# A change to a kernel

A Trainium2 kernel in raw Bass. Each change is traced through the code before it is run; then its result is given, and at the end why.

## The inputs

From the reference program:

~~~python
kernel_name = 'mk_gnn_preln_d2_gnn_r32_10fe89'
~~~

The reference program's inputs, by name, type and shape:

~~~text
x: float32 [50000, 128]
src: int32 [50000]
dst: int32 [50000]
edge_attr_64: float32 [50000, 64]
L0_gnn_Wq: float32 [128, 128]
L0_gnn_bq: float32 [128]
L0_gnn_Wk: float32 [128, 128]
L0_gnn_bk: float32 [128]
L0_gnn_Wv: float32 [128, 128]
L0_gnn_bv: float32 [128]
L0_gnn_Wskip: float32 [128, 128]
L0_gnn_bskip: float32 [128]
L1_gnn_W_kernel: float32 [128, 256]
L1_gnn_W_bias: float32 [256]
L1_gnn_We_kernel: float32 [64, 128]
L1_gnn_We_bias: float32 [128]
~~~

## The kernel

This version passes the check below. Parts that the changes do not touch are left out, as marked.

~~~python
from contextlib import ExitStack
import numpy as np
import concourse.bass as bass
from concourse import mybir
from concourse.alu_op_type import AluOpType as ALU
F32 = mybir.dt.float32
BF16 = mybir.dt.bfloat16
I32 = mybir.dt.int32
ACT = mybir.ActivationFunctionType
AX_X = mybir.AxisListType.X
N, D, E, HEADS, DE = 50000, 128, 50000, 4, 64
CH = D // HEADS
NODES = 100
TILES = N // NODES
WIN = 128
B = 10
BATCHES = TILES // B
PAIRS = B // 2
BH = B * HEADS
EPS = 1e-5
BIG = 3.0e38
SCALE = 1.0 / float(np.sqrt(CH))
ROWS = 125
EROWS = E // ROWS
TG = TILES // ROWS
RSQRT_BITS = float(0x5F3759DF)
NEWTON = 3
N_IDX, N_SEG, N_STAT, N_TILE, N_MID, N_FIN = 4, 3, 5 + 3 * NEWTON, 3 * PAIRS, 4, 4 * PAIRS
N_OUT = 3 * PAIRS
class Batch:
    def __init__(self, off, i=None):
        self.off, self.i = off, i
    def plus(self, n):
        return Batch(self.off + n, self.i)
    @property
    def par(self):
        return self.off % 2
    @property
    def known(self):
        return self.i is None
    def count(self, per, n):
        return self.off * per + n if self.known else self.i * (2 * per) + (self.off * per + n)
    def half(self, per, n):
        return (self.off // 2) * per + n if self.known else self.i * per + ((self.off // 2) * per + n)
def wait(eng, sem, value):
    if isinstance(value, int) and value <= 0:
        return
    eng.wait_ge(sem, value)
def pairs_ahead(k, j):
    return k.plus(j // PAIRS), j % PAIRS
def exists(k):
    return not k.known or 0 <= k.off < BATCHES
def steps(eng, body, first, last):
    inner = first + 3
    rounds = (last - 2 - inner) // 2
    for n in range(first, inner):
        body(Batch(n))
    with eng.Fori(0, rounds) as i:
        for n in (inner, inner + 1):
            body(Batch(n, i))
    for n in range(inner + 2 * rounds, last + 1):
        body(Batch(n))
def build(nc, x, edges, ea, Wq, bq, Wk, bk, Wv, bv, Ws, bs, W1, b1, We, be, out):
    x1 = nc.dram_tensor("x1_rows", (N, D), F32, kind="Internal").ap()
    starts_dram = nc.dram_tensor("window_starts", (TG, ROWS), I32, kind="Internal").ap()
    with ExitStack() as ctx:
        def sb(name, shape, dt=F32):
            return ctx.enter_context(nc.sbuf_tensor("sb_" + name, shape, dt))
        def bank(name):
            return ctx.enter_context(nc.psum_tensor("ps_" + name, [128, 512], F32))
        def sem(name):
            return ctx.enter_context(nc.semaphore(name))
# ... lines 73 to 112 left out
        xn = sb("xn", [NODES, 2, B, D])
        xs = sb("xs", [128, 2, B, D])
        st = sb("st", [128, 2, 2 * B, 6])
        ssum = sb("ssum", [128, 2 * B])
        sdif = sb("sdif", [128, 2 * B])
        svar = sb("svar", [128, 2 * B])
        sd2 = sb("sd2", [128, 2 * B])
        sv2 = sb("sv2", [128, 2 * B])
        var = sb("var", [128, 2 * B])
        guess = sb("guess", [128, 2, 2 * B], I32)
        nwt = sb("nwt", [128, 2, 2 * B])
        rstd = sb("rstd", [128, 2, 2 * B])
        shift = sb("shift", [128, 2, 2 * B])
# ... lines 126 to 128 left out
        qkv = sb("qkv", [128, 2, B, 3 * D])
# ... lines 130 to 135 left out
        xsk = sb("xsk", [NODES, 2, B, D])
        den = sb("den", [NODES, 2, HEADS])
        rden = sb("rden", [NODES, 2, HEADS])
        att = sb("att", [NODES, 2, D])
        xo = sb("xo", [NODES, 2, B, D])
        eaw = sb("eaw", [128, 2, B, 128])
        aggT = sb("aggT", [128, 2, 3, NODES])
        yself = sb("yself", [NODES, 2, D])
        deg = sb("deg", [NODES, 2, 1])
# ... lines 145 to 160 left out
        class Layer:
            def __init__(self, n):
                def s(name):
                    return sem(f"L{n}_{name}")
                self.win = [s("win_loaded0"), s("win_loaded1")]
                self.xn = [s("nodes_loaded0"), s("nodes_loaded1")]
                self.ea = [s("edge_feat_loaded0"), s("edge_feat_loaded1")]
                self.gat = [s("gathered0"), s("gathered1")]
                self.stored = [s("stored0"), s("stored1")]
                self.idx = s("idx_step")
                self.turned_idx = s("idx_turned")
                self.cols = s("gather_cols_ready")
                self.member = s("member_built")
                self.stat = s("stat_step")
                self.seg = s("segment_step")
                self.spread = s("rows_spread")
                self.shift = s("shift_ready")
                self.relu = s("relu_done")
                self.hT = s("h_turned")
                self.hT_sb = s("h_turned_copied")
                self.mT = s("member_turned")
                self.mT_sb = s("member_turned_copied")
                self.qkv = s("qkv_ready")
                self.qkv_sb = s("qkv_copied")
                self.dv = s("skip_and_qe_ready")
                self.tile = s("tile_step")
                self.aT = s("alpha_turned")
                self.maxT = s("max_turned")
                self.mid = s("mid_step")
                self.exp = s("exp_done")
                self.agg = s("agg_ready")
                self.fin = s("fin_step")
        L0, L1 = Layer(0), Layer(1)
# ... lines 194 to 196 left out
        def _(sp):
# ... lines 198 to 218 left out
            def windows(k):
                p = k.par
                wait(sp, L0.idx, k.plus(-2).count(N_IDX, 2))
                sp.wait_ge(starts_in, 16)
                for t in range(B):
                    start = sp.value_load(starts[0:1, bass.ds(k.count(B, t), 1)], min_val=0, max_val=E - WIN)
                    sp.dma_start(rows_i[t:t + 1, p, :],
                                 edges[bass.ds(start, WIN), :].rearrange("(o e) two -> o (e two)", o=1)
                                 ).then_inc(L0.win[p], 16)
            def features(k):
                p = k.par
                wait(sp, L1.agg, k.plus(-2).count(B, B))
                sp.wait_ge(starts_in, 16)
                for t in range(B):
                    start = sp.value_load(starts[0:1, bass.ds(k.count(B, t), 1)], min_val=0, max_val=E - WIN)
                    sp.dma_start(eaw[:, p, t, 0:DE], ea[bass.ds(start, WIN), :]).then_inc(L1.ea[p], 16)
            def nodes(L, k, table):
                p = k.par
                wait(sp, L.tile, k.plus(-2).count(N_TILE, N_TILE))
                wait(sp, L.relu, k.plus(-2).count(2 * B, 2 * B))
                rows = table[bass.ds(k.count(B * NODES, 0), B * NODES), :]
                sp.dma_start(xn[:, p, :, :], rows.rearrange("(t n) d -> n t d", n=NODES)).then_inc(L.xn[p], 16)
            def store(L, k, table, done_sem, per):
                p = k.par
                sp.wait_ge(done_sem, k.count(per, per))
                rows = table[bass.ds(k.count(B * NODES, 0), B * NODES), :]
                sp.dma_start(rows.rearrange("(t n) d -> n t d", n=NODES), xo[:, p, :, :]).then_inc(L.stored[p], 16)
            def step(L, table, to, done, per, k):
                if exists(k.plus(1)):
                    nodes(L, k.plus(1), table)
                    if L is L1:
                        features(k.plus(1))
                if L is L0 and exists(k.plus(3)):
                    windows(k.plus(3))
                if exists(k.plus(-1)):
                    store(L, k.plus(-1), to, done, per)
# ... lines 255 to 259 left out
            for p in range(2):
                sp.wait_ge(L0.stored[p], 16 * (BATCHES // 2))
            nodes(L1, Batch(0), x1)
            features(Batch(0))
# ... lines 264 to 267 left out
        def _(pool):
            pool.memset(ones[:], 1.0).then_inc(const_made, 1)
            pool.memset(ident[:], 0.0).then_inc(const_made, 1)
            pool.memset(rep[:], 0.0).then_inc(const_made, 1)
            pool.iota(iota[:], pattern=[[1, NODES]], base=0, channel_multiplier=0,
                      allow_small_or_imprecise_dtypes=True).then_inc(const_made, 1)
            pool.iota(n0tab[:], pattern=[[B * NODES, BATCHES]], base=0, channel_multiplier=NODES,
                      allow_small_or_imprecise_dtypes=True).then_inc(const_made, 1)
            pool.iota(thr[:], pattern=[[ROWS * NODES, TG]], base=0, channel_multiplier=NODES,
                      allow_small_or_imprecise_dtypes=True).then_inc(const_made, 1)
            pool.wait_ge(const_made, 6)
            pool.affine_select(out=ident[:], in_=ident[:], compare_op=ALU.not_equal, fill=1.0, base=0,
                               pattern=[[-1, 128]], channel_multiplier=1).then_inc(const_made, 1)
            pool.affine_select(out=rep[:].rearrange("p (t h) -> p t h", h=HEADS),
                               in_=rep[:].rearrange("p (t h) -> p t h", h=HEADS),
                               compare_op=ALU.not_equal, fill=1.0, base=0,
                               pattern=[[-1, B], [0, HEADS]], channel_multiplier=1).then_inc(const_made, 1)
            pool.wait_ge(search, 4)
            for g in range(TG):
                pool.indirect_dma_start(out=row_e[:, g, :], out_offset=None, in_=dst_rows,
                                        in_offset=bass.IndirectOffsetOnAxis(ap=row_i[:, g:g + 1], axis=0)
                                        ).then_inc(rows_gather, 16)
            def gathers(L, k, table):
                p = k.par
                pool.wait_ge(L.cols, k.count(1, 1))
                for t in range(B):
                    if t % 2 == 0:
                        wait(pool, L.relu, k.plus(-2).count(2 * B, 2 * t + 4))
                        pool.wait_ge(const_made, 8)
                    pool.indirect_dma_start(out=xs[:, p, t, :], out_offset=None, in_=table,
                                            in_offset=bass.IndirectOffsetOnAxis(ap=src_idx[:, p, t:t + 1], axis=0)
                                            ).then_inc(L.gat[p], 16)
            steps(pool, lambda k: gathers(L0, k, x), 0, BATCHES - 1)
            for p in range(2):
                pool.wait_ge(L0.stored[p], 16 * (BATCHES // 2))
            steps(pool, lambda k: gathers(L1, k, x1), 0, BATCHES - 1)
        @block.vector
        def _(dve):
# ... lines 306 to 309 left out
            dve.memset(bmsg[:], 0.0).then_inc(zeroed, 1)
            dve.memset(st[:], 0.0).then_inc(zeroed, 1)
            dve.memset(hT[:], 0.0).then_inc(zeroed, 1)
            dve.memset(alpha[:], 0.0).then_inc(zeroed, 1)
# ... lines 314 to 321 left out
            for g in range(TG):
                ins = dve.tensor_scalar(cmp1[:, g, :], ps_misc[0:ROWS, 0:EROWS], thr[:, g:g + 1], None, ALU.is_lt)
            ins.then_inc(search, 1)
            dve.wait_ge(search, 2)
            dve.tensor_reduce(cnt1[:], cmp1[:], AX_X, ALU.add).then_inc(search, 1)
            dve.wait_ge(search, 3)
            dve.tensor_scalar(row_f[:], cnt1[:], -1.0, 0.0, ALU.add, ALU.max)
            dve.tensor_scalar(row_i[:], cnt1[:], -1.0, 0.0, ALU.add, ALU.max).then_inc(search, 1)
            dve.wait_ge(rows_gather, 16 * TG)
            for g in range(TG):
                ins = dve.tensor_scalar(cmp2[:, g, :], row_e[:, g, 1::2], thr[:, g:g + 1], None, ALU.is_lt)
            ins.then_inc(search, 1)
            dve.wait_ge(search, 5)
            dve.tensor_reduce(cnt2[:], cmp2[:], AX_X, ALU.add).then_inc(search, 1)
            dve.wait_ge(search, 6)
            dve.scalar_tensor_tensor(lo_f[:], row_f[:], float(ROWS), cnt2[:], ALU.mult, ALU.add).then_inc(search, 1)
            dve.wait_ge(search, 7)
            dve.tensor_scalar(st_f[:], lo_f[:], float(E - WIN), None, ALU.min).then_inc(search, 1)
            dve.wait_ge(starts_turned, 1)
            dve.tensor_copy(st_i[:], ps_misc[0:TG, 0:ROWS]).then_inc(search, 1)
# ... lines 342 to 344 left out
            dve.wait_ge(bias_step, 1)
            dve.tensor_tensor(bres[:, 0, :], flat, bpart[:, 0, :], ALU.subtract).then_inc(bias_step, 1)
            dve.wait_ge(bias_step, 2)
            dve.tensor_copy(bpart[:, 1, :], bres[:, 0, :]).then_inc(bias_step, 1)
            dve.wait_ge(bias_step, 3)
            dve.tensor_tensor(bres[:, 1, :], bres[:, 0, :], bpart[:, 1, :], ALU.subtract).then_inc(bias_step, 1)
            dve.wait_ge(bias_step, 4)
            dve.tensor_copy(bpart[:, 2, :], bres[:, 1, :]).then_inc(bias_step, 1)
            dve.tensor_tensor(bmsg[:, 0:D], brow[:, 5, :], berow[:], ALU.add).then_inc(bias_step, 1)
            dve.memset(bmsg[:, D:D + 1], 1.0).then_inc(bias_step, 1)
            dve.tensor_copy(w1m[:, 0:D], w1[:, D:2 * D]).then_inc(bias_step, 1)
            def idx_rows(k):
                p = k.par
                dve.wait_ge(L0.win[p], k.half(16 * B, 16 * B))
                wait(dve, L0.turned_idx, k.plus(-2).count(1, 1))
                wait(dve, L0.spread, k.plus(-2).count(1, 1))
                pairs = rows_i[:, p, :].rearrange("b (e two) -> b e two", two=2)
                dve.tensor_copy(rows_f[:, p, 0, :], pairs[:, :, 0]).then_inc(L0.idx, 1)
                dve.tensor_scalar(rows_f[:, p, 1, :], pairs[:, :, 1], n0tab[:, bass.ds(k.count(1, 0), 1)], None,
                                  ALU.subtract).then_inc(L0.idx, 1)
            def idx_cols(k):
                dve.wait_ge(L0.turned_idx, k.count(1, 1))
                cols = bass.ds(k.count(B, 0), B)
                dve.tensor_copy(src_all[:, cols], ps_misc[:, 0:B]).then_inc(L0.idx, 1)
                dve.tensor_copy(drel_all[:, cols], ps_misc[:, B:2 * B]).then_inc(L0.idx, 1)
            def gather_cols(L, k):
                dve.wait_ge(L0.idx, k.count(N_IDX, 3))
                wait(dve, L.gat[k.par], k.half(16 * B, 0))
                dve.tensor_copy(src_idx[:, k.par, :], src_all[:, bass.ds(k.count(B, 0), B)]).then_inc(L.cols, 1)
            def segment_mask(k):
                p = k.par
                dve.wait_ge(L0.spread, k.count(1, 1))
                wait(dve, L0.seg, k.plus(-1).count(N_SEG, N_SEG))
                dve.tensor_copy(drep[:], ps_misc[0:BH, 0:WIN]).then_inc(L0.seg, 1)
                dve.wait_ge(L0.seg, k.count(N_SEG, 1))
                dve.tensor_tensor(dne[:], drep[:, 1:WIN], drep[:, 0:WIN - 1], ALU.not_equal).then_inc(L0.seg, 1)
                dve.wait_ge(L0.seg, k.count(N_SEG, 2))
                dve.tensor_scalar(segm[:, p, 1:WIN], dne[:], -BIG, None, ALU.mult).then_inc(L0.seg, 1)
            def members(L, k, used_sem, used):
                p = k.par
                dve.wait_ge(L0.idx, k.count(N_IDX, 4))
                wait(dve, used_sem, used)
                dve.tensor_tensor(member[:, p, :, :], drel_all[:, bass.ds(k.count(B, 0), B)].unsqueeze(2).to_broadcast([128, B, NODES]),
                                  iota[:].unsqueeze(1).to_broadcast([128, B, NODES]), ALU.is_equal
                                  ).then_inc(L.member, 1)
            def stats(L, k):
                p = k.par
                dve.wait_ge(L.xn[p], k.half(16, 16))
                dve.wait_ge(L.gat[p], k.half(16 * B, 16 * B))
                wait(dve, L.stat, k.plus(-1).count(N_STAT, N_STAT))
                for t in range(B):
                    dve.bn_stats(st[0:NODES, p, t, :], xn[:, p, t, :])
                    ins = dve.bn_stats(st[:, p, B + t, :], xs[:, p, t, :])
                ins.then_inc(L.stat, 1)
                dve.wait_ge(L.stat, k.count(N_STAT, 1))
                wait(dve, L.shift, k.plus(-1).count(1, 1))
                dve.tensor_tensor(ssum[:], st[:, p, :, 1], st[:, p, :, 4], ALU.add)
                dve.tensor_tensor(sdif[:], st[:, p, :, 1], st[:, p, :, 4], ALU.subtract)
                dve.tensor_tensor(svar[:], st[:, p, :, 2], st[:, p, :, 5], ALU.add).then_inc(L.stat, 1)
                dve.wait_ge(L.stat, k.count(N_STAT, 2))
                dve.scalar_tensor_tensor(sd2[:], sdif[:], 0.25, sdif[:], ALU.mult, ALU.mult)
                dve.tensor_scalar(sv2[:], svar[:], 1.0 / D, EPS, ALU.mult, ALU.add).then_inc(L.stat, 1)
                dve.wait_ge(L.stat, k.count(N_STAT, 3))
                dve.tensor_tensor(var[:], sd2[:], sv2[:], ALU.add).then_inc(L.stat, 1)
                dve.wait_ge(L.stat, k.count(N_STAT, 4))
                dve.tensor_scalar(guess[:, 0, :], var[:].bitcast(I32), -0.5, RSQRT_BITS, ALU.mult, ALU.add
                                  ).then_inc(L.stat, 1)
                for n in range(NEWTON):
                    y = guess[:, n % 2, :].bitcast(F32)
                    y_new = guess[:, (n + 1) % 2, :].bitcast(F32) if n < NEWTON - 1 else rstd[:, p, :]
                    dve.wait_ge(L.stat, k.count(N_STAT, 5 + 3 * n))
                    dve.tensor_tensor(nwt[:, 0, :], y, y, ALU.mult).then_inc(L.stat, 1)
                    dve.wait_ge(L.stat, k.count(N_STAT, 6 + 3 * n))
                    dve.scalar_tensor_tensor(nwt[:, 1, :], nwt[:, 0, :], -0.5, var[:], ALU.mult, ALU.mult
                                             ).then_inc(L.stat, 1)
                    dve.wait_ge(L.stat, k.count(N_STAT, 7 + 3 * n))
                    if n == NEWTON - 1:
                        wait(dve, L.relu, k.plus(-2).count(2 * B, 2 * B))
                    dve.scalar_tensor_tensor(y_new, nwt[:, 1, :], 1.5, y, ALU.add, ALU.mult).then_inc(L.stat, 1)
                dve.wait_ge(L.stat, k.count(N_STAT, N_STAT))
                dve.scalar_tensor_tensor(shift[:, p, :], ssum[:], -0.5, rstd[:, p, :], ALU.mult, ALU.mult
                                         ).then_inc(L.shift, 1)
            def segment_max(k):
                p = k.par
                dve.wait_ge(L0.aT, k.count(1, 1))
                wait(dve, L0.maxT, k.plus(-1).count(1, 1))
                dve.tensor_tensor_scan(fmax[:], segm[:, p, 0:WIN], ps_misc[0:BH, 0:WIN], -BIG, ALU.add, ALU.max
                                       ).then_inc(L0.mid, 1)
                dve.wait_ge(L0.mid, k.count(N_MID, 1))
                dve.tensor_tensor_scan(smax[:, ::-1], segm[:, p, 1:WIN + 1][:, ::-1], fmax[:, ::-1], -BIG,
                                       ALU.add, ALU.max).then_inc(L0.mid, 1)
            def below_max(k):
                p = k.par
                dve.wait_ge(L0.maxT, k.count(1, 1))
                wait(dve, L0.exp, k.plus(-1).count(1, 1))
                dve.tensor_tensor(dl[:], alpha[:, p, 0:BH], ps_misc[:, 0:BH], ALU.subtract).then_inc(L0.mid, 1)
            def weigh(k):
                p = k.par
                dve.wait_ge(L0.exp, k.count(1, 1))
                wait(dve, L0.agg, k.plus(-2).count(PAIRS, PAIRS))
                split = dict(h=HEADS)
                dve.tensor_tensor(vw[:, p, :, 0:D].rearrange("e t (h c) -> e t h c", **split),
                                  qkv[:, p, :, 2 * D:3 * D].rearrange("e t (h c) -> e t h c", **split),
                                  vw[:, p, :, D:D + HEADS].unsqueeze(3).to_broadcast([128, B, HEADS, CH]),
                                  ALU.mult).then_inc(L0.mid, 1)
            def pair_scores(k, j):
                p = k.par
                dve.wait_ge(L0.dv, k.count(PAIRS, j + 1))
                dve.wait_ge(L0.qkv_sb, k.count(B, 2 * j + 2))
                wait(dve, L0.tile, k.count(N_TILE, 3 * j))
                t2 = slice(2 * j, 2 * j + 2)
                dve.tensor_tensor(prod[:], ps_dv[:, 2 * D:4 * D].rearrange("e (t c) -> e t c", t=2),
                                  qkv[:, p, t2, D:2 * D], ALU.mult).then_inc(L0.tile, 1)
                if j == 0:
                    wait(dve, L0.fin, k.plus(-2).count(N_FIN, N_FIN))
                dve.tensor_tensor(xsk[:, p, t2, :], xn[:, p, t2, :],
                                  ps_dv[0:NODES, 0:2 * D].rearrange("e (t c) -> e t c", t=2), ALU.add
                                  ).then_inc(L0.tile, 1)
                dve.wait_ge(L0.tile, k.count(N_TILE, 3 * j + 1))
                if j == 0:
                    wait(dve, L0.mid, k.plus(-2).count(N_MID, 3))
                dve.tensor_reduce(alpha[:, p, 2 * HEADS * j:2 * HEADS * (j + 1)],
                                  prod[:].rearrange("e t (h c) -> e (t h) c", h=HEADS), AX_X, ALU.add
                                  ).then_inc(L0.tile, 1)
            def pair_out(k, j):
                p = k.par
                t2 = slice(2 * j, 2 * j + 2)
                dve.wait_ge(L0.agg, k.count(PAIRS, j + 1))
                a = ps_agg[0:NODES, 0:2 * (D + 4)].rearrange("n (t c) -> n t c", t=2)
                wait(dve, L0.fin, k.count(N_FIN, 4 * j))
                dve.tensor_scalar(den[:], a[:, :, D:D + HEADS], 1e-16, None, ALU.add).then_inc(L0.fin, 1)
                dve.wait_ge(L0.fin, k.count(N_FIN, 4 * j + 1))
                dve.reciprocal(rden[:], den[:]).then_inc(L0.fin, 1)
                dve.wait_ge(L0.fin, k.count(N_FIN, 4 * j + 2))
                dve.tensor_tensor(att[:].rearrange("n t (h c) -> n t h c", h=HEADS),
                                  a[:, :, 0:D].rearrange("n t (h c) -> n t h c", h=HEADS),
                                  rden[:].unsqueeze(3).to_broadcast([NODES, 2, HEADS, CH]), ALU.mult
                                  ).then_inc(L0.fin, 1)
                dve.wait_ge(L0.fin, k.count(N_FIN, 4 * j + 3))
                if j == 0:
                    wait(dve, L0.stored[p], k.half(16, 0))
                    dve.wait_ge(L0.tile, k.count(N_TILE, N_TILE))
                dve.tensor_tensor(xo[:, p, t2, :], att[:], xsk[:, p, t2, :], ALU.add).then_inc(L0.fin, 1)
            def step0(k):
                this, prev, nxt, nxt2 = (exists(k.plus(n)) for n in (0, -1, 1, 2))
                if this:
                    segment_mask(k)
                if nxt2:
                    idx_rows(k.plus(2))
                    idx_cols(k.plus(2))
                    gather_cols(L0, k.plus(2))
                if prev:
                    pair_scores(k.plus(-1), PAIRS - 1)
                    segment_max(k.plus(-1))
                if this:
                    pair_scores(k, 0)
                if prev:
                    below_max(k.plus(-1))
                if nxt:
                    stats(L0, k.plus(1))
                if this:
                    pair_scores(k, 1)
                if prev:
                    weigh(k.plus(-1))
                    pair_out(k.plus(-1), 0)
                if this:
                    pair_scores(k, 2)
                if prev:
                    pair_out(k.plus(-1), 1)
                    pair_out(k.plus(-1), 2)
                if this:
                    pair_scores(k, 3)
                if prev:
                    pair_out(k.plus(-1), 3)
                    pair_out(k.plus(-1), 4)
                if nxt:
                    members(L0, k.plus(1), L0.agg, k.plus(-1).count(PAIRS, PAIRS))
            for n in range(2):
                idx_rows(Batch(n))
                idx_cols(Batch(n))
                gather_cols(L0, Batch(n))
            members(L0, Batch(0), L0.agg, 0)
            stats(L0, Batch(0))
            steps(dve, step0, 0, BATCHES)
            def pair1(k, j):
                p, q = k.par, (k.par * PAIRS + j) % 2
                t2 = slice(2 * j, 2 * j + 2)
                dve.wait_ge(L1.qkv, k.count(B, 2 * j + 2))
                a = ps_self[q][0:NODES, 0:2 * D].rearrange("n (t c) -> n t c", t=2)
                m = ps_msg[q][0:NODES, 0:2 * (D + 4)].rearrange("n (t c) -> n t c", t=2)
                wait(dve, L1.tile, k.count(3 * PAIRS, 3 * j))
                dve.tensor_tensor(yself[:], xn[:, p, t2, :], a, ALU.add).then_inc(L1.tile, 1)
                dve.tensor_scalar(deg[:], m[:, :, D:D + 1], 1.0, None, ALU.max).then_inc(L1.tile, 1)
                dve.wait_ge(L1.tile, k.count(3 * PAIRS, 3 * j + 2))
                if j == 0:
                    wait(dve, L1.stored[p], k.half(16, 0))
                for t in range(2):
                    ins = dve.scalar_tensor_tensor(xo[:, p, 2 * j + t, :], m[:, t, 0:D], deg[:, t, :],
                                                   yself[:, t, :], ALU.mult, ALU.add)
                ins.then_inc(L1.tile, 1)
            def step1(k):
                nxt, nxt2 = (exists(k.plus(n)) for n in (1, 2))
                if nxt2:
                    gather_cols(L1, k.plus(2))
                pair1(k, 0)
                pair1(k, 1)
                if nxt:
                    stats(L1, k.plus(1))
                pair1(k, 2)
                if nxt:
                    members(L1, k.plus(1), L1.agg, k.plus(-1).count(B, B))
                pair1(k, 3)
                pair1(k, 4)
            for p in range(2):
                dve.wait_ge(L0.stored[p], 16 * (BATCHES // 2))
            for n in range(2):
                gather_cols(L1, Batch(n))
            members(L1, Batch(0), L1.agg, 0)
            stats(L1, Batch(0))
            steps(dve, step1, 0, BATCHES - 1)
        @block.scalar
        def _(act):
            def relu_pair(L, k, j, freed_sem, freed):
                p, q = k.par, (k.par * PAIRS + j) % 2
                if j == 0:
                    act.wait_ge(L.shift, k.count(1, 1))
                wait(act, freed_sem, freed)
                for t in range(2):
# ... lines 573 to 579 left out
            def copy_hT(k, j):
                q = (k.par * PAIRS + j) % 2
                act.wait_ge(L0.hT, k.count(PAIRS, j + 1))
                wait(act, L0.dv, k.count(PAIRS, j - 1))
                src = ps_hT[q][:, :].rearrange("c (t s n) -> c t s n", t=2, s=2)
                nc.scalar.copy(hT[:, q, :, 0, 0:NODES], src[:, :, 0, 0:NODES])
                nc.scalar.copy(hT[:, q, :, 1, :], src[:, :, 1, :]).then_inc(L0.hT_sb, 1)
            def copy_qkv(k, j):
                p = k.par
                for t in range(2 * j, 2 * j + 2):
                    act.wait_ge(L0.qkv, k.count(B, t + 1))
                    if t == 0:
                        wait(act, L0.mid, k.plus(-2).count(N_MID, 4))
                    nc.scalar.copy(qkv[:, p, t, :], ps_qkv[t % 2][:, 0:3 * D]).then_inc(L0.qkv_sb, 1)
            def copy_memberT(k, g):
                t, n = 4 * g, min(4, B - 4 * g)
                act.wait_ge(L0.mT, k.count(3, g + 1))
                if g == 0:
                    wait(act, L0.dv, k.plus(-1).count(PAIRS, PAIRS))
                nc.scalar.copy(memberT[:, t:t + n, :],
                               ps_mT[0:NODES, 0:n * WIN].rearrange("n (t e) -> n t e", e=WIN)).then_inc(L0.mT_sb, 1)
            def exps(k):
                p = k.par
                act.wait_ge(L0.mid, k.count(N_MID, 3))
                wait(act, L0.agg, k.plus(-2).count(PAIRS, PAIRS))
                nc.scalar.activation(vw[:, p, :, D:D + HEADS], dl[:].rearrange("e (t h) -> e t h", h=HEADS),
                                     ACT.Exp, scale=SCALE).then_inc(L0.exp, 1)
            def step0(k):
                this, prev = exists(k), exists(k.plus(-1))
                for j in range(PAIRS):
                    ahead, a = pairs_ahead(k, j + 2)
                    if exists(ahead) and (this or a >= 2):
                        relu_pair(L0, ahead, a, L0.hT, ahead.count(PAIRS, a - 1))
                    if this and j == 0:
                        copy_memberT(k, 0)
                    ahead, a = pairs_ahead(k, j + 1)
                    if exists(ahead) and (this or a >= 1):
                        copy_hT(ahead, a)
                    if this and j == 0:
                        copy_memberT(k, 1)
                    if this:
                        copy_qkv(k, j)
                    if this and j == 0:
                        copy_memberT(k, 2)
                    if prev and j == 1:
                        exps(k.plus(-1))
# ... lines 626 to 630 left out
            def copy_agg(k, t):
                act.wait_ge(L1.agg, k.count(B, t + 1))
                wait(act, L1.qkv, k.count(B, t - 1))
                nc.scalar.copy(aggT[:, t % 2, :, :],
                               ps_t1[t % 2][:, 0:3 * NODES].rearrange("c (s n) -> c s n", s=3)
                               ).then_inc(L1.hT_sb, 1)
            def step1(k):
                for j in range(PAIRS):
                    ahead, a = pairs_ahead(k, j + 2)
                    if exists(ahead):
                        relu_pair(L1, ahead, a, L1.agg, ahead.count(B, 2 * a - 2))
                    ahead, a = pairs_ahead(k, j + 1)
                    if exists(ahead):
                        copy_agg(ahead, 2 * a)
                        copy_agg(ahead, 2 * a + 1)
# ... lines 646 to 663 left out
            def turn_idx(k):
                p = k.par
                pe.wait_ge(L0.idx, k.count(N_IDX, 2))
                wait(pe, L0.idx, k.plus(-1).count(N_IDX, N_IDX))
                wait(pe, L0.seg, k.plus(-2).count(N_SEG, 1))
                wait(pe, L0.mid, k.plus(-4).count(N_MID, 3))
                pe.wait_ge(const_made, 8)
                nc.tensor.transpose(ps_misc[:, 0:B], rows_f[:, p, 0, :], ident[0:B, 0:B])
                nc.tensor.transpose(ps_misc[:, B:2 * B], rows_f[:, p, 1, :], ident[0:B, 0:B]
                                    ).then_inc(L0.turned_idx, 1)
            def spread_rows(k):
                wait(pe, L0.mid, k.plus(-2).count(N_MID, 3))
                pe.wait_ge(L0.idx, k.plus(1).count(N_IDX, N_IDX) if exists(k.plus(1)) else
                           k.count(N_IDX, N_IDX))
                nc.tensor.matmul(ps_misc[0:BH, 0:WIN], rep[:], rows_f[:, k.par, 1, :], start=True, stop=True
                                 ).then_inc(L0.spread, 1)
            def turn_members(k, g):
                p, t = k.par, 4 * g
                if g == 0:
                    pe.wait_ge(L0.member, k.count(1, 1))
                wait(pe, L0.mT_sb, k.count(3, g))
                for n in range(min(4, B - t)):
                    last = nc.tensor.transpose(ps_mT[0:NODES, n * WIN:(n + 1) * WIN], member[:, p, t + n, :], ident[:])
                last.then_inc(L0.mT, 1)
            def turn_h(k, j):
                q = (k.par * PAIRS + j) % 2
                pe.wait_ge(L0.relu, k.count(2 * B, 4 * j + 4))
                wait(pe, L0.hT_sb, k.count(PAIRS, j - 1))
                out4 = ps_hT[q][:, :].rearrange("c (t s n) -> c t s n", t=2, s=2)
                for t in range(2):
                    nc.tensor.transpose(out4[:, t, 0, 0:NODES], hn[:, q, t, :], ident[0:NODES, 0:NODES])
                    last = nc.tensor.transpose(out4[:, t, 1, :], hs[:, q, t, :], ident[:])
                last.then_inc(L0.hT, 1)
# ... lines 697 to 725 left out
            def turn_alpha(k):
                pe.wait_ge(L0.tile, k.count(N_TILE, N_TILE))
                pe.wait_ge(L0.seg, k.plus(1).count(N_SEG, 1) if exists(k.plus(1)) else
                           k.count(N_SEG, 1))
                if exists(k.plus(3)):
                    pe.wait_ge(L0.idx, k.plus(3).count(N_IDX, N_IDX))
                nc.tensor.transpose(ps_misc[:, 0:WIN], alpha[:, k.par, :], ident[:]).then_inc(L0.aT, 1)
            def turn_max(k):
                pe.wait_ge(L0.mid, k.count(N_MID, 2))
                pe.wait_ge(const_made, 8)
                nc.tensor.transpose(ps_misc[:, 0:BH], smax[:], ident[0:BH, 0:BH]).then_inc(L0.maxT, 1)
            def aggregate(k, j):
                p = k.par
                pe.wait_ge(L0.mid, k.count(N_MID, 4))
                wait(pe, L0.fin, k.count(N_FIN, 4 * j - 1))
                for t in range(2):
                    last = nc.tensor.matmul(ps_agg[0:NODES, t * (D + 4):(t + 1) * (D + 4)],
                                            member[:, p, 2 * j + t, :], vw[:, p, 2 * j + t, :],
                                            start=True, stop=True)
                last.then_inc(L0.agg, 1)
            def step0(k):
                this, prev = exists(k), exists(k.plus(-1))
                if this:
                    spread_rows(k)
                for j in range(PAIRS):
                    behind, a = pairs_ahead(k, j - 1)
                    if exists(behind) and (this or j == 0):
                        skip_and_qe(behind, a)
                    if this and j == 0:
                        turn_members(k, 0)
                        if exists(k.plus(2)):
                            turn_idx(k.plus(2))
                    ahead, a = pairs_ahead(k, j + 1)
                    if this and exists(ahead):
                        turn_h(ahead, a)
                    if this and j == 0:
                        turn_members(k, 1)
                    if this:
                        project(k, j)
                    if this and j == 0:
                        turn_members(k, 2)
                    if prev:
                        if j == 0:
                            turn_alpha(k.plus(-1))
                        if j == 1:
                            turn_max(k.plus(-1))
                        for n in ((), (), (0,), (1, 2), (3, 4))[j]:
                            aggregate(k.plus(-1), n)
# ... lines 774 to 789 left out
            def project1(k, t):
                j, q = t // 2, (k.par * PAIRS + t // 2) % 2
                pe.wait_ge(L1.hT_sb, k.count(B, t + 1))
                if t % 2 == 0:
                    wait(pe, L1.tile, k.count(3 * PAIRS, 3 * (j - 1)))
                a = ps_self[q][0:NODES, (t % 2) * D:(t % 2 + 1) * D]
                nc.tensor.matmul(a, aggT[:, t % 2, 0, :], w1[:, 0:D], start=True, stop=False)
                nc.tensor.matmul(a, ones_b[:, 0:NODES], bsplit[:, 4 * D:5 * D], start=False, stop=True)
                m = ps_msg[q][0:NODES, (t % 2) * (D + 4):(t % 2 + 1) * (D + 4)]
                nc.tensor.matmul(m, aggT[:, t % 2, 1, :], w1m[:], start=True, stop=False)
                nc.tensor.matmul(m, aggT[:, t % 2, 2, :], weaug[:], start=False, stop=True).then_inc(L1.qkv, 1)
            def step1(k):
                for j in range(PAIRS):
                    ahead, a = pairs_ahead(k, j + 1)
                    for t in range(2):
                        project1(k, 2 * j + t)
                        if exists(ahead):
                            turn_and_sum(ahead, 2 * a + t)
# ... lines 808 to 810 left out
_ORDER = ["x", "edges", "edge_attr_64", "L0_gnn_Wq", "L0_gnn_bq", "L0_gnn_Wk", "L0_gnn_bk", "L0_gnn_Wv", "L0_gnn_bv",
          "L0_gnn_Wskip", "L0_gnn_bskip", "L1_gnn_W_kernel", "L1_gnn_W_bias", "L1_gnn_We_kernel", "L1_gnn_We_bias"]
def kernel(**inputs):
    import concourse.bacc as bacc
    from concourse.bass_utils import run_bass_kernel_spmd
    arrays = {n: np.ascontiguousarray(v) for n, v in inputs.items()}
    arrays["edges"] = np.stack([arrays.pop("src"), arrays.pop("dst")], axis=1)
    nc = bacc.Bacc("TRN2", target_bir_lowering=False, num_devices=1)
    ins = {f"in_{n}": arrays[n] for n in _ORDER}
    args = [nc.dram_tensor(n, a.shape, mybir.dt.from_np(a.dtype), kind="ExternalInput").ap() for n, a in ins.items()]
    out = nc.dram_tensor("out_rows", (N, D), F32, kind="ExternalOutput").ap()
    build(nc, *args, out)
    r = run_bass_kernel_spmd(nc, [ins], core_ids=[0])
    return r.results[0]["out_rows"]
~~~

## The check

Each version is built for the chip and then run in the instruction-level simulator with its race detector on. The run must end, and the outputs must be finite and agree with the reference within bounds. A version can fail by a data race, a semaphore race, a deadlock, NaN or inf, wrong values, a read of memory that it has not written, or a refusal by the build. The simulator fills memory that was never written with NaN and refuses most reads of bytes that still belong to an earlier tile.

## Change 1, to the kernel above

~~~diff
--- before.py
+++ after.py
@@ -25,7 +25,7 @@
 TG = TILES // ROWS
 RSQRT_BITS = float(0x5F3759DF)
 NEWTON = 3
-N_IDX, N_SEG, N_STAT, N_TILE, N_MID, N_FIN = 4, 3, 5 + 3 * NEWTON, 3 * PAIRS, 4, 4 * PAIRS
+N_IDX, N_SEG, N_STAT, N_TILE, N_MID, N_FIN = 4, 3, 4 + 3 * NEWTON, 3 * PAIRS, 4, 4 * PAIRS
 N_OUT = 3 * PAIRS
 class Batch:
     def __init__(self, off, i=None):
@@ -171,6 +171,7 @@
                 self.turned_idx = s("idx_turned")
                 self.cols = s("gather_cols_ready")
                 self.member = s("member_built")
+                self.bn = s("bn_stats_done")
                 self.stat = s("stat_step")
                 self.seg = s("segment_step")
                 self.spread = s("rows_spread")
@@ -387,43 +388,62 @@
                 dve.tensor_tensor(member[:, p, :, :], drel_all[:, bass.ds(k.count(B, 0), B)].unsqueeze(2).to_broadcast([128, B, NODES]),
                                   iota[:].unsqueeze(1).to_broadcast([128, B, NODES]), ALU.is_equal
                                   ).then_inc(L.member, 1)
-            def stats(L, k):
+            def source_stats(L, k, first, last):
+                p = k.par
+                if first == 0:
+                    dve.wait_ge(L.gat[p], k.half(16 * B, 16 * B))
+                    wait(dve, L.stat, k.plus(-2).count(N_STAT, 1))
+                for t in range(first, last):
+                    ins = dve.bn_stats(st[:, p, B + t, :], xs[:, p, t, :])
+                if last == B:
+                    ins.then_inc(L.bn, 1)
+            def node_stats(L, k):
                 p = k.par
                 dve.wait_ge(L.xn[p], k.half(16, 16))
-                dve.wait_ge(L.gat[p], k.half(16 * B, 16 * B))
-                wait(dve, L.stat, k.plus(-1).count(N_STAT, N_STAT))
                 for t in range(B):
-                    dve.bn_stats(st[0:NODES, p, t, :], xn[:, p, t, :])
-                    ins = dve.bn_stats(st[:, p, B + t, :], xs[:, p, t, :])
-                ins.then_inc(L.stat, 1)
-                dve.wait_ge(L.stat, k.count(N_STAT, 1))
-                wait(dve, L.shift, k.plus(-1).count(1, 1))
-                dve.tensor_tensor(ssum[:], st[:, p, :, 1], st[:, p, :, 4], ALU.add)
-                dve.tensor_tensor(sdif[:], st[:, p, :, 1], st[:, p, :, 4], ALU.subtract)
-                dve.tensor_tensor(svar[:], st[:, p, :, 2], st[:, p, :, 5], ALU.add).then_inc(L.stat, 1)
-                dve.wait_ge(L.stat, k.count(N_STAT, 2))
-                dve.scalar_tensor_tensor(sd2[:], sdif[:], 0.25, sdif[:], ALU.mult, ALU.mult)
-                dve.tensor_scalar(sv2[:], svar[:], 1.0 / D, EPS, ALU.mult, ALU.add).then_inc(L.stat, 1)
-                dve.wait_ge(L.stat, k.count(N_STAT, 3))
-                dve.tensor_tensor(var[:], sd2[:], sv2[:], ALU.add).then_inc(L.stat, 1)
-                dve.wait_ge(L.stat, k.count(N_STAT, 4))
-                dve.tensor_scalar(guess[:, 0, :], var[:].bitcast(I32), -0.5, RSQRT_BITS, ALU.mult, ALU.add
-                                  ).then_inc(L.stat, 1)
-                for n in range(NEWTON):
-                    y = guess[:, n % 2, :].bitcast(F32)
-                    y_new = guess[:, (n + 1) % 2, :].bitcast(F32) if n < NEWTON - 1 else rstd[:, p, :]
-                    dve.wait_ge(L.stat, k.count(N_STAT, 5 + 3 * n))
-                    dve.tensor_tensor(nwt[:, 0, :], y, y, ALU.mult).then_inc(L.stat, 1)
-                    dve.wait_ge(L.stat, k.count(N_STAT, 6 + 3 * n))
-                    dve.scalar_tensor_tensor(nwt[:, 1, :], nwt[:, 0, :], -0.5, var[:], ALU.mult, ALU.mult
-                                             ).then_inc(L.stat, 1)
-                    dve.wait_ge(L.stat, k.count(N_STAT, 7 + 3 * n))
-                    if n == NEWTON - 1:
+                    ins = dve.bn_stats(st[0:NODES, p, t, :], xn[:, p, t, :])
+                ins.then_inc(L.bn, 1)
+            def stat_step(L, k, n):
+                p = k.par
+                if n == 0:
+                    dve.wait_ge(L.bn, k.count(2, 2))
+                    wait(dve, L.shift, k.plus(-1).count(1, 1))
+                    dve.tensor_tensor(ssum[:], st[:, p, :, 1], st[:, p, :, 4], ALU.add)
+                    dve.tensor_tensor(sdif[:], st[:, p, :, 1], st[:, p, :, 4], ALU.subtract)
+                    dve.tensor_tensor(svar[:], st[:, p, :, 2], st[:, p, :, 5], ALU.add).then_inc(L.stat, 1)
+                    return
+                dve.wait_ge(L.stat, k.count(N_STAT, n))
+                if n == 1:
+                    dve.scalar_tensor_tensor(sd2[:], sdif[:], 0.25, sdif[:], ALU.mult, ALU.mult)
+                    dve.tensor_scalar(sv2[:], svar[:], 1.0 / D, EPS, ALU.mult, ALU.add).then_inc(L.stat, 1)
+                elif n == 2:
+                    dve.tensor_tensor(var[:], sd2[:], sv2[:], ALU.add).then_inc(L.stat, 1)
+                elif n == 3:
+                    dve.tensor_scalar(guess[:, 0, :], var[:].bitcast(I32), -0.5, RSQRT_BITS, ALU.mult, ALU.add
+                                      ).then_inc(L.stat, 1)
+                elif n < N_STAT:
+                    m = (n - 4) // 3
+                    y = guess[:, m % 2, :].bitcast(F32)
+                    if (n - 4) % 3 == 0:
+                        dve.tensor_tensor(nwt[:, 0, :], y, y, ALU.mult).then_inc(L.stat, 1)
+                    elif (n - 4) % 3 == 1:
+                        dve.scalar_tensor_tensor(nwt[:, 1, :], nwt[:, 0, :], -0.5, var[:], ALU.mult, ALU.mult
+                                                 ).then_inc(L.stat, 1)
+                    elif m < NEWTON - 1:
+                        dve.scalar_tensor_tensor(guess[:, (m + 1) % 2, :].bitcast(F32), nwt[:, 1, :], 1.5, y,
+                                                 ALU.add, ALU.mult).then_inc(L.stat, 1)
+                    else:
                         wait(dve, L.relu, k.plus(-2).count(2 * B, 2 * B))
-                    dve.scalar_tensor_tensor(y_new, nwt[:, 1, :], 1.5, y, ALU.add, ALU.mult).then_inc(L.stat, 1)
-                dve.wait_ge(L.stat, k.count(N_STAT, N_STAT))
-                dve.scalar_tensor_tensor(shift[:, p, :], ssum[:], -0.5, rstd[:, p, :], ALU.mult, ALU.mult
-                                         ).then_inc(L.shift, 1)
+                        dve.scalar_tensor_tensor(rstd[:, p, :], nwt[:, 1, :], 1.5, y,
+                                                 ALU.add, ALU.mult).then_inc(L.stat, 1)
+                else:
+                    dve.scalar_tensor_tensor(shift[:, p, :], ssum[:], -0.5, rstd[:, p, :], ALU.mult, ALU.mult
+                                             ).then_inc(L.shift, 1)
+            def all_stats(L, k):
+                source_stats(L, k, 0, B)
+                node_stats(L, k)
+                for n in range(N_STAT + 1):
+                    stat_step(L, k, n)
             def segment_max(k):
                 p = k.par
                 dve.wait_ge(L0.aT, k.count(1, 1))
@@ -466,57 +486,73 @@
                 dve.tensor_reduce(alpha[:, p, 2 * HEADS * j:2 * HEADS * (j + 1)],
                                   prod[:].rearrange("e t (h c) -> e (t h) c", h=HEADS), AX_X, ALU.add
                                   ).then_inc(L0.tile, 1)
-            def pair_out(k, j):
+            def out_step(k, j, n):
                 p = k.par
                 t2 = slice(2 * j, 2 * j + 2)
-                dve.wait_ge(L0.agg, k.count(PAIRS, j + 1))
                 a = ps_agg[0:NODES, 0:2 * (D + 4)].rearrange("n (t c) -> n t c", t=2)
-                wait(dve, L0.fin, k.count(N_FIN, 4 * j))
-                dve.tensor_scalar(den[:], a[:, :, D:D + HEADS], 1e-16, None, ALU.add).then_inc(L0.fin, 1)
-                dve.wait_ge(L0.fin, k.count(N_FIN, 4 * j + 1))
-                dve.reciprocal(rden[:], den[:]).then_inc(L0.fin, 1)
-                dve.wait_ge(L0.fin, k.count(N_FIN, 4 * j + 2))
-                dve.tensor_tensor(att[:].rearrange("n t (h c) -> n t h c", h=HEADS),
-                                  a[:, :, 0:D].rearrange("n t (h c) -> n t h c", h=HEADS),
-                                  rden[:].unsqueeze(3).to_broadcast([NODES, 2, HEADS, CH]), ALU.mult
-                                  ).then_inc(L0.fin, 1)
-                dve.wait_ge(L0.fin, k.count(N_FIN, 4 * j + 3))
-                if j == 0:
-                    wait(dve, L0.stored[p], k.half(16, 0))
-                    dve.wait_ge(L0.tile, k.count(N_TILE, N_TILE))
-                dve.tensor_tensor(xo[:, p, t2, :], att[:], xsk[:, p, t2, :], ALU.add).then_inc(L0.fin, 1)
+                if n == 0:
+                    dve.wait_ge(L0.agg, k.count(PAIRS, j + 1))
+                wait(dve, L0.fin, k.count(N_FIN, 4 * j + n))
+                if n == 0:
+                    dve.tensor_scalar(den[:], a[:, :, D:D + HEADS], 1e-16, None, ALU.add).then_inc(L0.fin, 1)
+                elif n == 1:
+                    dve.reciprocal(rden[:], den[:]).then_inc(L0.fin, 1)
+                elif n == 2:
+                    dve.tensor_tensor(att[:].rearrange("n t (h c) -> n t h c", h=HEADS),
+                                      a[:, :, 0:D].rearrange("n t (h c) -> n t h c", h=HEADS),
+                                      rden[:].unsqueeze(3).to_broadcast([NODES, 2, HEADS, CH]), ALU.mult
+                                      ).then_inc(L0.fin, 1)
+                else:
+                    if j == 0:
+                        wait(dve, L0.stored[p], k.half(16, 0))
+                        dve.wait_ge(L0.tile, k.count(N_TILE, N_TILE))
+                    dve.tensor_tensor(xo[:, p, t2, :], att[:], xsk[:, p, t2, :], ALU.add).then_inc(L0.fin, 1)
             def step0(k):
                 this, prev, nxt, nxt2 = (exists(k.plus(n)) for n in (0, -1, 1, 2))
+                def out_and_stats(j, first):
+                    for n in range(4):
+                        if prev:
+                            out_step(k.plus(-1), j, n)
+                        if nxt and first is not None and first + n <= N_STAT:
+                            stat_step(L0, k.plus(1), first + n)
                 if this:
                     segment_mask(k)
                 if nxt2:
                     idx_rows(k.plus(2))
+                if nxt:
+                    source_stats(L0, k.plus(1), 0, 4)
+                if nxt2:
                     idx_cols(k.plus(2))
                     gather_cols(L0, k.plus(2))
                 if prev:
                     pair_scores(k.plus(-1), PAIRS - 1)
+                if nxt:
+                    source_stats(L0, k.plus(1), 4, B)
+                if prev:
                     segment_max(k.plus(-1))
                 if this:
                     pair_scores(k, 0)
                 if prev:
                     below_max(k.plus(-1))
                 if nxt:
-                    stats(L0, k.plus(1))
+                    node_stats(L0, k.plus(1))
+                if prev:
+                    weigh(k.plus(-1))
+                if nxt:
+                    stat_step(L0, k.plus(1), 0)
                 if this:
                     pair_scores(k, 1)
-                if prev:
-                    weigh(k.plus(-1))
-                    pair_out(k.plus(-1), 0)
+                if nxt:
+                    stat_step(L0, k.plus(1), 1)
+                out_and_stats(0, 2)
                 if this:
                     pair_scores(k, 2)
-                if prev:
-                    pair_out(k.plus(-1), 1)
-                    pair_out(k.plus(-1), 2)
+                out_and_stats(1, 6)
+                out_and_stats(2, 10)
                 if this:
                     pair_scores(k, 3)
-                if prev:
-                    pair_out(k.plus(-1), 3)
-                    pair_out(k.plus(-1), 4)
+                out_and_stats(3, None)
+                out_and_stats(4, None)
                 if nxt:
                     members(L0, k.plus(1), L0.agg, k.plus(-1).count(PAIRS, PAIRS))
             for n in range(2):
@@ -524,43 +560,62 @@
                 idx_cols(Batch(n))
                 gather_cols(L0, Batch(n))
             members(L0, Batch(0), L0.agg, 0)
-            stats(L0, Batch(0))
+            all_stats(L0, Batch(0))
             steps(dve, step0, 0, BATCHES)
-            def pair1(k, j):
+            def sum_step(k, j, n):
                 p, q = k.par, (k.par * PAIRS + j) % 2
                 t2 = slice(2 * j, 2 * j + 2)
-                dve.wait_ge(L1.qkv, k.count(B, 2 * j + 2))
                 a = ps_self[q][0:NODES, 0:2 * D].rearrange("n (t c) -> n t c", t=2)
                 m = ps_msg[q][0:NODES, 0:2 * (D + 4)].rearrange("n (t c) -> n t c", t=2)
-                wait(dve, L1.tile, k.count(3 * PAIRS, 3 * j))
-                dve.tensor_tensor(yself[:], xn[:, p, t2, :], a, ALU.add).then_inc(L1.tile, 1)
-                dve.tensor_scalar(deg[:], m[:, :, D:D + 1], 1.0, None, ALU.max).then_inc(L1.tile, 1)
-                dve.wait_ge(L1.tile, k.count(3 * PAIRS, 3 * j + 2))
-                if j == 0:
-                    wait(dve, L1.stored[p], k.half(16, 0))
-                for t in range(2):
-                    ins = dve.scalar_tensor_tensor(xo[:, p, 2 * j + t, :], m[:, t, 0:D], deg[:, t, :],
-                                                   yself[:, t, :], ALU.mult, ALU.add)
-                ins.then_inc(L1.tile, 1)
+                if n == 0:
+                    dve.wait_ge(L1.qkv, k.count(B, 2 * j + 2))
+                    wait(dve, L1.tile, k.count(N_OUT, 3 * j))
+                    dve.tensor_tensor(yself[:], xn[:, p, t2, :], a, ALU.add).then_inc(L1.tile, 1)
+                elif n == 1:
+                    dve.tensor_scalar(deg[:], m[:, :, D:D + 1], 1.0, None, ALU.max).then_inc(L1.tile, 1)
+                else:
+                    dve.wait_ge(L1.tile, k.count(N_OUT, 3 * j + 2))
+                    if j == 0:
+                        wait(dve, L1.stored[p], k.half(16, 0))
+                    for t in range(2):
+                        ins = dve.scalar_tensor_tensor(xo[:, p, 2 * j + t, :], m[:, t, 0:D], deg[:, t, :],
+                                                       yself[:, t, :], ALU.mult, ALU.add)
+                    ins.then_inc(L1.tile, 1)
             def step1(k):
                 nxt, nxt2 = (exists(k.plus(n)) for n in (1, 2))
+                def sums(j, first):
+                    for n in range(3):
+                        sum_step(k, j, n)
+                        if nxt and first is not None:
+                            stat_step(L1, k.plus(1), first + n)
                 if nxt2:
                     gather_cols(L1, k.plus(2))
-                pair1(k, 0)
-                pair1(k, 1)
-                if nxt:
-                    stats(L1, k.plus(1))
-                pair1(k, 2)
-                if nxt:
+                if nxt:
+                    source_stats(L1, k.plus(1), 0, 6)
+                sums(0, None)
+                if nxt:
+                    source_stats(L1, k.plus(1), 6, B)
+                if nxt:
+                    node_stats(L1, k.plus(1))
+                    stat_step(L1, k.plus(1), 0)
+                sums(1, 1)
+                if nxt:
+                    stat_step(L1, k.plus(1), 4)
                     members(L1, k.plus(1), L1.agg, k.plus(-1).count(B, B))
-                pair1(k, 3)
-                pair1(k, 4)
+                sums(2, 5)
+                if nxt:
+                    stat_step(L1, k.plus(1), 8)
+                sums(3, 9)
+                if nxt:
+                    for n in range(12, N_STAT + 1):
+                        stat_step(L1, k.plus(1), n)
+                sums(4, None)
             for p in range(2):
                 dve.wait_ge(L0.stored[p], 16 * (BATCHES // 2))
             for n in range(2):
                 gather_cols(L1, Batch(n))
             members(L1, Batch(0), L1.agg, 0)
-            stats(L1, Batch(0))
+            all_stats(L1, Batch(0))
             steps(dve, step1, 0, BATCHES - 1)
         @block.scalar
         def _(act):
~~~

### Trace

1. The hunks in order.
 - N_STAT goes from 14 to 13; it scales every `L.stat` wait.
 - A new semaphore `L.bn` is added, one per layer.
 - `stats` is split into `source_stats` (xs, `st[:, p, B+t]`), `node_stats` (xn, `st[0:NODES, p, t]`), `stat_step` (ssum, sdif, svar, sd2, sv2, var, guess, nwt, rstd, shift) and `all_stats`.
 - `pair_out` becomes `out_step` with n = 0..3 (den, rden, att, xo, ps_agg, `L0.fin`).
 - DVE `step0` is reordered: source statistics come early, `weigh` precedes `pair_scores(k, 1)`, and statistics are interleaved with output steps.
 - `pair1` becomes `sum_step` (yself, deg, xo, `L1.tile`), `step1` is interleaved in the same way, and `members` moves up.

2. Counts. `stat_step` increments `L.stat` at n=0, 1, 2, 3 and at n=4..12 (three per Newton round), 13 in all; n=13 increments `L.shift`. N_STAT is 4 + 9 = 13, so they agree. Step n waits `k.count(N_STAT, n)`: for batch 1, n=1 this is 14, reached by 13 plus its own first. Newton: m=0 reads guess0 and writes guess1, m=1 reads guess1 and writes guess0, m=2 reads guess0 and writes rstd at n=12. This matches the old chain. `L.bn` gets 2 per batch, and `dve.wait_ge(L.bn, k.count(2, 2))` needs both.

3. Are all steps emitted exactly once? In L0: 0, 1, then `out_and_stats(0, 2)` gives 2..5, `(1, 6)` gives 6..9, `(2, 10)` gives 10..13. In L1: 0, then `sums(1, 1)` gives 1..3, 4, `sums(2, 5)` gives 5..7, 8, `sums(3, 9)` gives 9..11, then 12 and 13. Both are complete and ascending. `sum_step` runs n=0..2, so `range(3)` fits. At k=0 there is no prev, yet the statistics still run inside the n loop. At k=499 and 500 `nxt` is false, so none are emitted.

4. Overwriting st. `source_stats(k+1)` writes parity p, last read by step 0 of batch k-1. It waits `L.stat, k.plus(-2).count(N_STAT, 1)` relative to its own batch; for batch 2 the value is 1, met when svar of batch 0 completes. The ssum and sdif reads precede svar on the same queue, and the PSUM page of the Trainium skill calls the VectorE queue strict FIFO. For batches 0 and 1 the values are negative and skipped; in layer 0 nothing was read by then. `node_stats` carries no such wait, but follows `source_stats` on the same engine.

5. Does the single `L.bn` increment cover bn_stats in two pieces (0..3, then 4..9, with other instructions between)? The increment rides on t=9, the last of the ten on the same FIFO. `node_stats` increments afterwards on t=9 as well. Before reading st the engine waits for both, which also answers the Trainium skill's VectorE warning that a same-engine read after write needs a semaphore.

6. Scratch overwrites across batches. ssum is last read by shift; step 0 waits `L.shift, k.plus(-1).count(1, 1)`. sdif, svar, sd2, sv2, var, guess and nwt were last read before the previous batch's n=13, which sits behind a wait for 13 increments. rstd and shift of parity p are guarded by the `L.relu` wait for k-2 at n=12. xn and xs are reloaded behind `L.relu`; relu waits `L.shift`, which follows the `L.bn` wait.

7. Can the early L0 source wait stall for ever? In DVE step k it needs gathers(k+1), which need `L0.cols` of k+1 (DVE step k-1) and `L0.relu` of k-1 complete. relu(k-1, 4) is in ACT step k-1 at j=2 and waits hT(k-1) for 3, i.e. turn_h(k-1, 2) at PE step k-1, j=1. The printed waits before that (among them turn_idx(k+1), turn_alpha and turn_max of k-2, exps(k-2)) need segment_mask(k-1), idx_rows(k+1), pair_scores(k-2, 4), idx_cols(k+1), segment_max and below_max of k-2, all in DVE step k-1. Nothing from DVE step k is needed. `node_stats(k+1)` needs nodes(k+1), which waits tile(k-1): pair_scores(k-1, 4) precedes it in the same step.

8. `weigh(k-1)` before `pair_scores(k, 1)`. It needs exps(k-1) at the end of ACT j=1, after copy_qkv(k, 1), and below_max(k-1), which needs turn_max at the end of PE j=1. PE j=1 runs skip_and_qe(k, 0), turn_h(k, 2) and project(k, 1); pair_scores(k, 1) consumes skip_and_qe(k, 1), issued at PE j=2. So no cycle appears. The order of `L0.mid` increments (scan, scan, below_max, weigh) is unchanged. qkv of k-1 is already covered by pair_scores(k-1, 4) waiting all ten copies.

9. Later shift in L0. ACT step k, j=3 starts with relu_pair(k+1, 0), which blocks on `L.shift`. The shift now follows pair_scores(k, 2) and out pairs 0..2 of k-1.
 - pair_scores(k, 2) needs qkv_sb of 6, from ACT j=2, and dv of 3, from PE j=3.
 - Out pair 2 needs aggregate(k-1, 2) at the end of PE j=3. Before it stand turn_h(k, 4), needing relu(k, 4) at ACT j=2, and project(k, 3), whose pair was copied by copy_hT(k, 3) at ACT j=2; project's bank waits are left out.
 - aggregate(k-1, 1) and (k-1, 2) wait fin 3 and 7, emitted before.
 So the shift needs ACT only through j=2 on the printed lines. pair_scores(k, 3), which needs copy_qkv(k, 3) at ACT j=3, comes after the shift.

10. The same question in L1. Shift(k+1) comes after sums(3), which waits qkv of 8: project1(k, 7) at PE j=3 with copy_agg(k, 7) at ACT j=2. copy_agg(k, 7) needs qkv of 6, project1(k, 5) at PE j=2, and agg of 8, turn_and_sum(k, 7) at PE j=2. project1(k, 6) waits tile 6, from sums(0) and sums(1). turn_and_sum(k, 8), between projects 6 and 7, uses relu(k, 4) from ACT j=2; its other waits are left out. sums(4) needs copy_agg(k, 8) at ACT j=3 and is placed after shift, so the blocked relu is freed in time.
 Early source statistics(k+1) need relu(k-1), whose last pair waits agg(k-1) of 6, from PE step k-1. `members(k+1)` waits agg of all of k-1, finished at PE step k-1, j=3.

11. Output chains. `out_step` waits `k.count(N_FIN, 4 * j + n)`, the old values 4j..4j+3, and keeps the agg, stored and tile waits. aggregate's next bank write still waits the n=2 read. `sum_step` keeps tile 3j and 3j+2, and deg's reuse is covered by the 3j wait. The interleaved statistics touch none of these buffers.

12. Loop and resources. Rolled batches n=3, 4 use `i*26 + off*13 + n` for stat and `i*4 + ...` for bn; inner rounds 247 cover 3..496 in L0, where all neighbours exist. Two more semaphores bring the layers from 66 to 68, against the 256 on the core, of which some are reserved; the few global ones leave room. No new operand or engine form appears.

13. Weighing: the riskiest new access is the early bn_stats write into `st[:, p, B+t]` with two batches in flight, closed by `wait(dve, L.stat, k.plus(-2).count(N_STAT, 1))`. The riskiest ordering is the later shift before ACT j=3, which the printed lines close; what remains is hidden waits in project, skip_and_qe and turn_and_sum. The forecast is a pass.

Verdict before the run: it passes the check (chance of passing: 88 in 100).

### Result

The version passed the check.

## Why change 1 passed

A near version deadlocked:

~~~text
DeadlockException: Deadlock detected!
simulate(): machine quiescent with 5 timeline(s) still parked — deadlock:
  Core 0: ACT waits for DVE, DVE waits for PE, PE waits for ACT.
  The program has branches, so an instruction said to be still to come may never run.
  Core 0: ACT is stuck at I-6969 (EventSemaphore, just before kernel.py:627): L1_shift_ready (Sem164) is 1 and must be >= 2. DVE I-5393 (TensorScalarPtr, kernel.py:440) would add 1, but comes 10 instructions after I-5376, where DVE is stuck; 6 more instructions would add to it.
[cut]
~~~

From that version to this one:

~~~diff
--- before.py
+++ after.py
@@ -596,17 +596,19 @@
                 if nxt:
                     source_stats(L1, k.plus(1), 6, B)
-                sums(1, None)
                 if nxt:
                     node_stats(L1, k.plus(1))
                     stat_step(L1, k.plus(1), 0)
-                sums(2, 1)
+                sums(1, 1)
                 if nxt:
                     stat_step(L1, k.plus(1), 4)
                     members(L1, k.plus(1), L1.agg, k.plus(-1).count(B, B))
-                sums(3, 5)
-                sums(4, 8)
-                if nxt:
-                    for n in range(11, N_STAT + 1):
+                sums(2, 5)
+                if nxt:
+                    stat_step(L1, k.plus(1), 8)
+                sums(3, 9)
+                if nxt:
+                    for n in range(12, N_STAT + 1):
                         stat_step(L1, k.plus(1), n)
+                sums(4, None)
             for p in range(2):
                 dve.wait_ge(L0.stored[p], 16 * (BATCHES // 2))
~~~

The easiest break is in layer 1's `step1`, where the last statistics step for batch k+1 (`L.shift`) must be issued before the DVE blocks on `sums(4, None)`. `sum_step(k, 4, 0)` waits `L1.qkv` for 10 of batch k. That needs `project1(k, 8)` and `(k, 9)`, which wait `L1.hT_sb` on `copy_agg(k, 8)` and `(k, 9)`. ACT issues those copies at j=3, after `relu_pair(L1, ahead, a, ...)` for batch k+1, whose first wait is `act.wait_ge(L.shift, k.count(1, 1))`.

The passing version runs `for n in range(12, N_STAT + 1)` before `sums(4, None)`, so shift needs only `sums(3, 9)`. That waits qkv 8, fed by `copy_agg(k, 7)` at ACT j=2.

The near version put steps 8 to 13 behind the start of `sums(4, 8)`. Its message is that cycle: ACT at `L1_shift_ready` 1, needing 2 (batch 1, so k=0), DVE waiting for PE, PE for ACT. I-5376 is likely the qkv wait of `sums(4)`: from it, yself, deg, two xo writes and steps 8 to 13 make ten compute instructions, the last being shift.

The deciding rule comes from code and message: each engine's program blocks at its first unmet wait.

The trace in hindsight. The forecast was right. Step 10 decided it: it follows `sums(3)` to `copy_agg(k, 7)` at ACT j=2 and notes that `sums(4)` needs `copy_agg(k, 8)` at j=3 "and is placed after shift"; the near version's message shows that reversal deadlocking. Steps 3 and 12 are false in one count: BATCHES is 500 // 10 = 50, not 500, so `nxt` is false at k=49 and 50 (not 499 and 500), and L0 has (50 - 2 - 3) // 2 = 22 inner rounds covering 3..46 (not 247 covering 3..496). All neighbours of those batches exist too, so the conclusions stand. Recounted and right: N_STAT 4 + 9 = 13, steps 0 to 13 each emitted once, 66 layer semaphores becoming 68. Steps 8 to 10 leaned on left-out lines (project, skip_and_qe, turn_and_sum), and steps 9 and 10 say so; the pass settles that their waits close no cycle in the simulator. Step 13 ranks the `st` overwrite as the riskiest access and this ordering beside it. The chip is not run.

To carry over. When a dependent chain is interleaved with steps that wait on other engines, find where another engine blocks on the chain's last increment, and check that no step issued before that increment needs work queued behind that block.
